# A change to a kernel

A Trainium2 kernel in raw Bass. Each change is traced through the code before it is run; then its result is given, and at the end why.

## The inputs

From the reference program:

~~~python
kernel_name = 'mk_decoder_preln_d1_seqx_r8_404d3a'
~~~

The reference program's inputs, by name, type and shape:

~~~text
x: float32 [4, 256, 256]
ctx_2048: float32 [4, 256, 256]
L0_attn_w_qkv: float32 [768, 256]
L0_attn_w_o: float32 [256, 256]
L0_ffn_w1: float32 [1024, 256]
L0_ffn_b1: float32 [1024]
L0_ffn_w2: float32 [256, 1024]
L0_ffn_b2: float32 [256]
~~~

## The kernel

This version passes the check below. Parts that the changes do not touch are left out, as marked.

~~~python
from contextlib import ExitStack
import concourse.bass as bass
from concourse import mybir
ALU = mybir.AluOpType
ACT = mybir.ActivationFunctionType
AX = mybir.AxisListType
F32 = mybir.dt.float32
F32R = mybir.dt.float32r
BF16 = mybir.dt.bfloat16
P = 128
MAXROW = 96
NEG = -1.0e30
ROUND = 12582912.0
EPS_LN = 1e-5
EPS_RMS = 1e-6
EPS_Q = 1e-5
S_RING = 2
T_RING = 3
WARM_UP = 10
class Unit:
    def __init__(self, u, kind, b, c, heads, first):
        self.u, self.kind, self.b, self.c, self.heads, self.first = u, kind, b, c, heads, first
        self.end = first + heads
GEN_USES = {"q_w": 1, "k_w": 1, "v_w": 1, "wo_t": 1, "w1_t": 2, "w2_t": 3, "ctx_t": 1, "xt": 1, "q": 1, "k": 1, "v": 1,
            "max": 1, "den": 1, "spread": 1, "proj": 1, "turn1": 1, "up": 2, "turn2": 1, "down": 1}
def plan(B):
    units, first = [], 0
    for kind, heads in (("self", 8), ("cross", 4)):
        for b in range(B):
            for c in range(2):
                units.append(Unit(len(units), kind, b, c, heads, first))
                first += heads
    NU, n1 = len(units), 2 * B
    END = 8
    at = {}
    def put(u, point, *step):
        at.setdefault((u, point), []).append(step)
    for i in range(4):
        put(0, 2 * i + 1, "sign", 0, i)
        put(2, 2 * i + 1, "sign", 1, i)
    put(0, END, "wo_t", 0)
    put(1, 3, "w1_t", 0)
    put(3, 3, "w2_t", 0)
    for b in range(B):
        if b >= 1:
            put(2 * b - 3, 1 if b == 1 else 6, "xt", b)
            put(2 * b - 3, 3 if b == 1 else END, "q", b)
            put(2 * b - 3, 5 if b == 1 else END, "k", b)
            put(2 * b - 2, END, "v", b)
        put(2 * b + 3, 4, "proj", b)
        put(2 * b + 4, 2, "norm2", b)
    for b in range(B):
        for c in range(2):
            put(n1 - 2 + 2 * b + c, (4 if b == 0 else 0), "k2", b, c)
        if b >= 1:
            put(n1 - 2 + 2 * b, 0, "load2", b)
        put(2 * b + 4, END, "store2", b)
        put(max(2 * b + 5, n1 - 2 + b // 2 * 2), END, "q2", b)
        put(n1 - 2 + b, END, "ctx_t", b)
    for b in range(B):
        for c in range(2):
            v = n1 + 2 * b + c
            put(v + 2, END, "norm3", b, c)
            put(v + 3, 1, "codes", b, c)
            put(v + 3, 2, "turn1", b, c)
            put(v + 3, END, "up", b, c)
            put(v + 3, END, "gelu", b, c)
            put(v + 4, 2, "peak", b, c)
            put(v + 4, 3, "round", b, c)
            put(v + 5, 0, "codes2", b, c)
            put(v + 5, 1, "turn2", b, c)
            put(v + 5, 3, "down", b, c)
    slots = {}
    for u in range(-1, NU + 1):
        steps = []
        for i in range(8):
            steps.append(("head", i))
            if i == 0 and 0 <= u < NU:
                steps.append(("max", u, 1))
            if u + 1 < NU and i == units[u + 1].heads // 2:
                steps.append(("max", u + 1, 0))
            pace = 2 if u < n1 else 1
            if 0 <= u - 1 < NU and i % pace == pace - 1 and i // pace < 4:
                steps.append(("values", u - 1, i // pace))
                if i // pace == 3:
                    steps.append(("sums", u - 1))
            if i == 0 and 0 <= u - 2 < NU:
                steps.append(("den", u - 2))
            if i == 1 and 0 <= u - 2 < NU:
                steps.append(("spread", u - 2))
            steps += at.get((u, i), [])
        steps += at.get((u, END), [])
        slots[u] = steps
    slots[NU + 1] = []
    for name, back in [("den", 0), ("codes", 1), ("turn1", 1), ("codes2", 3), ("spread", 0), ("turn2", 3),
                       ("norm3", 0), ("up", 1), ("gelu", 1), ("down", 3), ("peak", 2), ("codes", 0), ("turn1", 0),
                       ("round", 2), ("codes2", 2), ("up", 0), ("gelu", 0), ("turn2", 2), ("peak", 1), ("down", 2),
                       ("round", 1), ("codes2", 1), ("turn2", 1), ("peak", 0), ("down", 1), ("round", 0),
                       ("codes2", 0), ("turn2", 0), ("down", 0)]:
        un = units[NU - 1 - back]
        slots[NU + 1].append((name, un.u) if name in ("den", "spread") else (name, un.b, un.c))
    start = [("q_w", 0), ("k_w", 0), ("xt", 0), ("q", 0), ("k", 0), ("v_w", 0), ("v", 0)]
    return units, start, slots
def decoder(nc, x, ctx, w_qkv, w_o, w1, b1, w2, b2, out, scratch):
    B, S, D = x.shape
    H, HD = 16, D // 16
    H2 = 8
    HD2 = S // H2
    INNER = w1.shape[0]
    C = S // P
    J = INNER // P
    SCALE1 = float(HD) ** -0.5
    SCALE2 = float(HD2) ** -0.5
    HC = H // 2
    R1, R2 = HD, HD2
    assert C == 2 and D == 2 * P and 3 * R2 == MAXROW and 3 * R1 <= MAXROW
    units, start, slots = plan(B)
    NU = len(units)
# ... lines 119 to 124 left out
    for step in steps_in_order:
        if step[0] == "proj":
            l_seq[(1, step[1], 0)] = len(l_seq) + 1
        if step[0] == "spread" and units[step[1]].kind == "cross":
            l_seq[(2, units[step[1]].b, units[step[1]].c)] = len(l_seq) + 1
    with ExitStack() as stack:
        def sb(name, shape, dt=F32):
            return stack.enter_context(nc.sbuf_tensor(name, shape, dt))
        def sem(name):
            return stack.enter_context(nc.semaphore(name))
        ps_s = stack.enter_context(nc.psum_tensor("ps_s", [P, S_RING, 512], F32))
        ps_t = stack.enter_context(nc.psum_tensor("ps_t", [P, T_RING, 512], F32))
        ps_v = stack.enter_context(nc.psum_tensor("ps_v", [P, 512], F32))
        ps_g = stack.enter_context(nc.psum_tensor("ps_g", [P, 2, 512], F32))
        xs = sb("xs", [P, B, C, D])
        ident = sb("ident", [P, P])
        identb = sb("identb", [P, P], BF16)
        identr = sb("identr", [P, P], F32R)
# ... lines 143 to 167 left out
        k_lo = sb("k_lo", [P, C, S], F32R)
        v_one = sb("v_one", [P, 2, C, H, 2, HD])
        q_st = sb("q_st", [P, 2, HC, C, S], F32R)
        k_st = sb("k_st", [P, 2, HC, C, S], F32R)
        mx = sb("mx", [P, 2, 8, 3])
        mx_late = sb("mx_late", [P, 2, 8])
        neg = sb("neg", [HC // 2, 2, S], F32R)
        probs = sb("probs", [P, 2, HC * 384])
        summed = sb("summed", [P, 2, 512])
        rec = sb("rec", [P, C, 8])
        attn = sb("attn", [P, C, P])
        rec_rows = attn
        ret = sb("ret", [P, S])
        attn_t = sb("attn_t", [P, 2, C, S])
        y2_hi = sb("y2_hi", [P, C, D], F32R)
        y2_lo = sb("y2_lo", [P, C, D], F32R)
        ctx_raw = sb("ctx_raw", [P, 2, C, D])
        ctx_t = sb("ctx_t", [P, B, 2, S])
        ctx_st = sb("ctx_st", [MAXROW, H2, D])
        def cross(st, b):
            return st[:, b // 2].rearrange("p (b h) c t -> p b (h c) t", b=2)[:, b % 2]
        def cross_free(eng, b):
            eng.wait_ge(s["t_full"], units[2 * (B - 2 + b // 2) + 1].end)
        y3_q = sb("y3_q", [P, C, D], BF16)
        y3_t = sb("y3_t", [P, 2, S], BF16)
        sc = sb("sc", [P, B, 16, C])
        hid = v_one[:].rearrange("p a c h o e -> p a (c h o e)")
        junk = sb("junk", [P, INNER], BF16)
        h_q = w_sign[:].rearrange("p (c i) -> p c i", c=C)
        h_m = w_raw[:, 0:INNER]
        y3 = w_raw[:, INNER:INNER + C * D].rearrange("p (c f) -> p c f", c=C)
        y3_m = w_raw[:, INNER + C * D:INNER + 2 * C * D].rearrange("p (c f) -> p c f", c=C)
        h_t = sb("h_t", [P, C, J, P], BF16)
        names = """x2b_ready x_in0 x_in1 x_in2 x_in3 wqkv_in wo_in w1_in w2_in bias_in
            const_ready const_step pads0_ready pads1_ready v_ones_ready mask_done sum_ready rec_ready mx_ready
            gen_full0 gen_full1 gen_free0 gen_free1
            s_full s_free t_full exp_done pv_full
              sign_done
            y1_ready  q_hi_ready  k_hi_ready  v_ready
             row_in0 row_in1
            var_ready rstd_ready y2_hi_ready y2_lo_ready k2_hi_ready k2_ready
             peak1_ready scale1_out  y3q_ready   gelu_done sq_done
            peak2_ready scale2_out round2_done hq_ready   out_stored
            dve_step act_step pool_step""".split()
        s = {name: sem(name) for name in names}
        for name in ("q_stacked", "k_stacked", "ctx_in", "ctx_st_in", "y2_out", "q2_in"):
            s[name] = [sem(f"{name}{b}") for b in range(B)]
        x_in = [s[f"x_in{b}"] for b in range(B)]
        row_in = [s["row_in0"], s["row_in1"]]
        gen_full = [s["gen_full0"], s["gen_full1"]]
        gen_free = [s["gen_free0"], s["gen_free1"]]
        def gen(piece, i=0):
            k = gen_of[piece + (i,)]
            return k, ps_g[:, k % 2, :]
        def wait_gen_free(eng, k):
            if k >= 2:
                eng.wait_ge(gen_free[k % 2], k // 2)
        def wait_gen_done(eng, piece, i=0):
            k = gen_of[piece + (i,)]
            eng.wait_ge(gen_free[k % 2], k // 2 + 1)
        def wait_gen_full(eng, k):
            eng.wait_ge(gen_full[k % 2], k // 2 + 1)
        def stack_tiles(un):
            tiles = []
            for i in range(un.heads):
                if un.kind == "self":
                    q = q_st[:, un.b % 2, i, un.c, :]
                    k = k_st[:, un.b % 2, i, un.c, :]
                else:
                    q = cross(q_st, un.b)[:, 4 * un.c + i, :]
                    k = cross(k_st, un.b)[:, 4 * un.c + i, :]
                tiles.append((q, k))
            return tiles
        def prob(un, i):
            w = 384 if un.kind == "self" else 512
            return probs[:, un.u % 2, i * w:(i + 1) * w]
        block = stack.enter_context(nc.Block())
        @block.sync
        def _(sp):
            def load_rows(b):
                if b >= 2:
                    wait_gen_done(sp, ("ctx_t", b - 2))
                sp.dma_start(ctx_raw[:, b % 2], ctx[b].rearrange("(c p) n -> p c n", p=P)).then_inc(s["ctx_in"][b], 16)
            def load_stack(b):
                if b >= 1:
                    sp.wait_ge(s["k2_ready"], C * b)
                for g in range(3):
                    sp.dma_start(ctx_st[R2 * g:R2 * (g + 1)],
                                 ctx[b].rearrange("(h d) n -> d h n", d=R2)).then_inc(s["ctx_st_in"][b], 16)
            def restack(b, name):
                if b >= 2:
                    sp.wait_ge(s["t_full"], units[2 * (b - 2) + 1].end)
                sp.wait_ge(s["pads0_ready" if b == 0 else "pads1_ready"], 2)
                hi, lo, rows, st, done = {"q": (q_hi, q_lo, (0, 1, 2), q_st, "q_stacked"),
                                          "k": (k_hi, k_lo, (0, 2, 1), k_st, "k_stacked")}[name]
                sp.wait_ge(s[name + "_hi_ready"], b + 1)
                for g, part in zip(rows, (hi, hi, lo)):
                    if part is lo:
                        wait_gen_done(sp, (name, b))
                    sp.dma_start(
                        st[R1 * g:R1 * (g + 1), b % 2].bitcast(F32), part[:].bitcast(F32)
                    ).then_inc(s[done][b], 16)
            def y2_store(b):
                sp.wait_ge(s["y2_hi_ready"], b + 1)
                sp.dma_start(scratch[b, 0].rearrange("(c p) f -> p c f", p=P),
                             y2_hi[:].bitcast(F32)).then_inc(s["y2_out"][b], 16)
                sp.wait_ge(s["y2_lo_ready"], b + 1)
                sp.dma_start(scratch[b, 1].rearrange("(c p) f -> p c f", p=P),
                             y2_lo[:].bitcast(F32)).then_inc(s["y2_out"][b], 16)
            def y2_stack(b):
                sp.wait_ge(s["y2_out"][b], 32)
                cross_free(sp, b)
                for g, part in enumerate((0, 0, 1)):
                    sp.dma_start(cross(q_st, b)[R2 * g:R2 * (g + 1)].bitcast(F32),
                                 scratch[b, part].rearrange("(h d) f -> d h f", d=R2)).then_inc(s["q2_in"][b], 16)
            def max_rows(un, half):
                wait_gen_done(sp, ("max", un.u, half))
                n = un.heads // 2
                if un.kind == "self":
                    dst = q_st[MAXROW:MAXROW + 1, un.b % 2, n * half:n * (half + 1), un.c, :]
                else:
                    at = 4 * un.c + n * half
                    dst = cross(q_st, un.b)[MAXROW:MAXROW + 1, at:at + n, :]
                sp.dma_start(dst.bitcast(F32), neg[0:n, half].bitcast(F32)).then_inc(row_in[half], 16)
            sp.dma_start(xs[:, 0], x[0].rearrange("(c p) f -> p c f", p=P)).then_inc(x_in[0], 16)
# ... lines 293 to 298 left out
            for step in steps_in_order:
                name, b = step[0], step[1]
                if name in ("q", "k"):
                    restack(b, name)
                if name == "k" and b == 0:
                    load_stack(0)
                    load_rows(0)
# ... lines 306 to 316 left out
                if name == "q2":
                    y2_stack(b)
                if name == "load2":
                    load_stack(b)
                if name == "ctx_t" and b + 2 < B:
                    load_rows(b + 2)
                if name == "down":
                    c = step[2]
                    wait_gen_done(sp, step)
                    sp.dma_start(out[b, c * P:(c + 1) * P, :], xs[:, b, c, :]).then_inc(s["out_stored"], 16)
            sp.wait_ge(s["out_stored"], 16 * B * C)
        @block.gpsimd
        def _(pool):
            steps = [0]
            def link(ins):
                steps[0] += 1
                ins.then_inc(s["pool_step"], 1)
                pool.wait_ge(s["pool_step"], steps[0])
            pool.memset(ident[:], 0.0).then_inc(s["const_step"], 1)
            pool.memset(expo[:, 0, :], -0.5)
            pool.memset(expo[:, 1, :], -1.0)
            pool.memset(ones[:], 1.0)
            pool.memset(ret[:, 0:P], 0.0).then_inc(s["const_step"], 1)
            pool.wait_ge(s["const_step"], 2)
            link(pool.affine_select(out=ident[:], in_=ident[:], compare_op=ALU.not_equal, fill=1.0, base=0,
                                    pattern=[[-1, P]], channel_multiplier=1))
            pool.tensor_copy(identb[:], ident[:])
            pool.tensor_copy(identr[:], ident[:])
            for c in range(C):
                last = pool.affine_select(out=mask[:, c, :], in_=ret[:, 0:P], compare_op=ALU.is_ge, fill=NEG, base=0,
                                          pattern=[[-1, P]], channel_multiplier=1)
            last.then_inc(s["const_ready"], 1)
            splits, roots, scaled = [0], [0], [0, 0]
            def lo_context(b, c):
                pool.wait_ge(s["k2_hi_ready"], C * b + c + 1)
                k2 = cross(k_st, b)[R2:2 * R2, 4 * c:4 * c + 4]
                pool.wait_ge(s["mask_done"], 4 * 2 * B)
                pool.wait_ge(s["y2_lo_ready"], splits[0])
                pool.wait_ge(s["rstd_ready"], roots[0])
                if scaled[0]:
                    pool.wait_ge(s["x2b_ready"], scaled[0])
                if scaled[1]:
                    pool.wait_ge(s["scale2_out"], scaled[1])
                pool.tensor_tensor(k2, ctx_st[R2:2 * R2, 4 * c:4 * c + 4], k2.bitcast(F32),
                                   ALU.subtract).then_inc(s["k2_ready"], 1)
                pool.wait_ge(s["k2_ready"], C * b + c + 1)
            def causal(un, i):
                pool.wait_ge(s["exp_done"], un.first + i + 1)
                p = probs[:, un.u % 2, (i - 1) * 384:(i + 1) * 384].rearrange("p (h w) -> p h w", h=2)[:, :, 0:2 * P]
                p = p.rearrange("p h (c m) -> p h c m", c=C)
                pool.affine_select(out=p, in_=p, compare_op=ALU.is_ge, fill=0.0, base=0,
                                   pattern=[[0, 2], [0, C], [1, P]], channel_multiplier=-1).then_inc(s["mask_done"], 1)
            def inverse_root(l, b, c=None):
                n = l_seq[(l, b, c or 0)]
                cs = slice(0, C) if c is None else slice(c, c + 1)
                pool.wait_ge(s["var_ready"], n)
                pool.tensor_tensor(rstd[:, l, b, cs], var_e[:, l, b, cs], expo[:, 0, cs], ALU.pow).then_inc(s["rstd_ready"], 1)
                roots[0] = n
            def quant_scale(b, c, peak, rms, w, g, a):
                v = sc[:, b, :, c:c + 1]
                link(pool.tensor_scalar(v[:, 4], v[:, peak], v[:, rms], EPS_Q, ALU.mult, ALU.max))
                link(pool.tensor_tensor(v[:, 5], v[:, 4], expo[:, 1, 0:1], ALU.pow))
                pool.tensor_scalar(v[:, a], v[:, 4], w_mean[:, w:w + 1], 1.0 / 127.0, ALU.mult, ALU.mult)
                return pool.tensor_scalar(v[:, g], v[:, 5], v[:, rms], 127.0, ALU.mult, ALU.mult)
            def norm3(b, c):
                v = sc[:, b, :, c:c + 1]
                r = rstd[:, 2, b, c:c + 1]
                pool.wait_ge(s["rstd_ready"], l_seq[(2, b, c)])
                link(pool.tensor_scalar(v[:, 3], mv[:, 2, b, c, 1:2], r, r, ALU.mult, ALU.mult))
                link(pool.tensor_scalar(v[:, 0], v[:, 3], EPS_RMS, float(D), ALU.add, ALU.mult))
                link(pool.tensor_tensor(v[:, 1], v[:, 0], expo[:, 0, 0:1], ALU.pow))
                if (b, c) == (0, 0):
                    wait_gen_done(pool, ("w2_t", 0), 2)
                    pool.wait_ge(s["bias_in"], 32)
                pool.wait_ge(s["peak1_ready"], C * b + c + 1)
                quant_scale(b, c, 2, 1, 0, 6, 9).then_inc(s["scale1_out"], 1)
                pool.tensor_tensor(xs[:, b, c, :], xs[:, b, c, :], b2_all[:], ALU.add).then_inc(s["x2b_ready"], 1)
                scaled[0] = C * b + c + 1
            for b in range(B):
                inverse_root(0, b)
                if b < 2:
                    link(pool.memset(k_st[:, b].bitcast(F32), 0.0))
                    link(pool.memset(k_st[MAXROW:MAXROW + 1, b].bitcast(F32), 1.0))
                    pool.sem_inc(s["pads0_ready" if b == 0 else "pads1_ready"], 1)
            for u in sorted(slots):
                for step in slots[u]:
                    name, b = step[0], step[1]
                    if name == "head" and 0 <= u < NU and units[u].kind == "self" and b % 2:
                        causal(units[u], b)
                    if name == "spread" and units[b].kind == "cross":
                        inverse_root(2, units[b].b, units[b].c)
                    if name == "k2" and b >= 1:
                        lo_context(b, step[2])
                    if name == "proj":
                        inverse_root(1, b)
                    if name == "norm2":
                        pool.wait_ge(s["y2_hi_ready"], b + 1)
                        if b >= 1:
                            pool.wait_ge(s["y2_out"][b - 1], 32)
                        pool.tensor_tensor(y2_lo[:], y2[:], y2_hi[:].bitcast(F32), ALU.subtract).then_inc(s["y2_lo_ready"], 1)
                        splits[0] = b + 1
                    if name == "norm3":
                        norm3(b, step[2])
                    if name == "peak":
                        c = step[2]
                        v = sc[:, b, :, c:c + 1]
                        pool.wait_ge(s["sq_done"], C * b + c + 1)
                        link(pool.tensor_scalar(v[:, 7], v[:, 10], EPS_RMS * INNER, None, ALU.add))
                        link(pool.tensor_tensor(v[:, 8], v[:, 7], expo[:, 0, 0:1], ALU.pow))
                        pool.wait_ge(s["peak2_ready"], C * b + c + 1)
                        quant_scale(b, c, 11, 8, 1, 12, 13).then_inc(s["scale2_out"], 1)
                        scaled[1] = C * b + c + 1
        @block.scalar
        def _(act):
            steps = [0]
            def link(ins):
                steps[0] += 1
                ins.then_inc(s["act_step"], 1)
                act.wait_ge(s["act_step"], steps[0])
            def sign(w, i):
                if i == 0:
                    act.wait_ge(s[("w1_in", "w2_in")[w]], 16)
                n = INNER * D // P // 4
                link(act.activation(w_sign[:, i * n:(i + 1) * n], w_raw[:, i * n:(i + 1) * n], ACT.Abs,
                                    accum_out=w_abs[:, i, w:w + 1]))
                act.activation(w_sign[:, i * n:(i + 1) * n], w_raw[:, i * n:(i + 1) * n],
                               ACT.Sign).then_inc(s["sign_done"], 1)
            def signs_turned(w, t_dst):
                for i in range(2):
                    k, tile = gen((w, 0), i)
                    wait_gen_full(act, k)
                    act.activation(t_dst(i), tile.bitcast(BF16).rearrange("p (j o) -> p j o", j=J),
                                   ACT.Copy).then_inc(gen_free[k % 2], 1)
            def projection(name):
                i = ("q_w", "k_w", "v_w").index(name)
# ... lines 452 to 455 left out
                if i < 2:
                    for f in range(2):
                        last = act.activation(dst[:, f].rearrange("p (c d h) -> p c h d", c=C, d=HD),
                                              src[:, f].rearrange("p (c h d) -> p c h d", c=C, d=HD), ACT.Copy)
                else:
                    last = act.activation(dst, src, ACT.Copy)
                last.then_inc(gen_free[k % 2], 1)
            def turned_rows(b):
                k, tile = gen(("xt", b))
                wait_gen_full(act, k)
                act.activation(x_t[:], tile.rearrange("p (f t) -> p f t", f=2), ACT.Copy).then_inc(gen_free[k % 2], 1)
            def high(b, name, hi, stacked, ready):
                k, tile = gen((name, b))
                wait_gen_full(act, k)
                if b >= 1:
                    act.wait_ge(s[stacked][b - 1], 48)
                act.activation(hi[:], tile.rearrange("p (c t) -> p c t", c=C), ACT.Copy).then_inc(s[ready], 1)
            def values_in(b):
                k, tile = gen(("v", b))
                wait_gen_full(act, k)
                if b >= 2:
                    act.wait_ge(s["pv_full"], 2 * b - 2)
                if b == 0:
                    act.wait_ge(s["v_ones_ready"], 1)
                act.activation(v_one[:, b % 2, :, :, 0, :], tile.rearrange("p (t h d) -> p t h d", t=C, d=HD),
                               ACT.Copy).then_inc(gen_free[k % 2], 1)
            def exp(un, i):
                if i == 0 and un.u >= 2:
                    act.wait_ge(s["pv_full"], un.u - 1)
                t = un.first + i
                act.wait_ge(s["t_full"], t + 1)
                src = ps_t[:, t % T_RING, P:512] if un.kind == "self" else ps_t[:, t % T_RING, :]
                act.activation(prob(un, i), src, ACT.Exp,
                               scale=SCALE1 if un.kind == "self" else SCALE2).then_inc(s["exp_done"], 1)
            def sums(un):
                act.wait_ge(s["pv_full"], un.u + 1)
                if un.u >= 2:
                    wait_gen_done(act, ("den" if units[un.u - 2].kind == "self" else "spread", un.u - 2))
                act.activation(summed[:, un.u % 2], ps_v[:], ACT.Copy).then_inc(s["sum_ready"], 1)
            def attended(un):
                k, tile = gen(("spread", un.u))
                wait_gen_full(act, k)
                if un.b >= 2:
                    wait_gen_done(act, ("proj", un.b - 2))
                act.activation(attn_t[:, un.b % 2, un.c, :], tile[:, 0:256], ACT.Copy).then_inc(gen_free[k % 2], 1)
            def gelu(b, c):
                for i in range(2):
                    wait_gen_done(act, ("up", b, c), i)
                act.activation(hid[:, c, :], hid[:, c, :], ACT.Gelu).then_inc(s["gelu_done"], 1)
                act.wait_ge(s["gelu_done"], C * b + c + 1)
                act.activation(junk[:], hid[:, c, :], ACT.Square,
                               accum_out=sc[:, b, 10, c:c + 1]).then_inc(s["sq_done"], 1)
                act.wait_ge(s["sq_done"], C * b + c + 1)
            def rounded(b, c):
                act.wait_ge(s["scale2_out"], C * b + c + 1)
                act.activation(hid[:, c, :], hid[:, c, :], ACT.Copy, scale=sc[:, b, 12, c:c + 1],
                               bias=ROUND).then_inc(s["round2_done"], 1)
            def turned_codes2(b, c):
                k, tile = gen(("turn2", b, c))
                wait_gen_full(act, k)
                act.activation(h_t[:, c], tile.bitcast(BF16).rearrange("p (j t) -> p j t", j=J),
                               ACT.Copy).then_inc(gen_free[k % 2], 1)
            def turned_codes(b, c):
                k, tile = gen(("turn1", b, c))
                wait_gen_full(act, k)
                act.activation(y3_t[:, :, c * P:(c + 1) * P], tile[:, 0:P].bitcast(BF16).rearrange("p (f t) -> p f t", f=2),
                               ACT.Copy).then_inc(gen_free[k % 2], 1)
            def rest(name, b):
                if name == "wo_t":
                    k, tile = gen((name, 0))
                    wait_gen_full(act, k)
                    act.activation(wo_t[:], tile.rearrange("p (e o) -> p e o", e=2), ACT.Copy).then_inc(gen_free[k % 2], 1)
                if name == "w1_t":
                    signs_turned("w1_t", lambda i: w1_t[:, i, :].rearrange("p (j o) -> p j o", j=J))
                if name == "w2_t":
                    signs_turned("w2_t", lambda i: w2_t[:, :, i * P:(i + 1) * P])
                    k, tile = gen((name, 0), 2)
                    wait_gen_full(act, k)
                    act.activation(w_mean[:], tile[:, 0:2], ACT.Copy, scale=1.0 / (INNER * D)).then_inc(gen_free[k % 2], 1)
                if name == "ctx_t":
                    k, tile = gen((name, b))
                    wait_gen_full(act, k)
                    act.activation(ctx_t[:, b], tile.rearrange("p (k t) -> p k t", k=2), ACT.Copy).then_inc(gen_free[k % 2], 1)
            for u, step in [(None, step) for step in start] + [(u, step) for u in sorted(slots) for step in slots[u]]:
                name, b = step[0], step[1]
                if name == "head" and 0 <= u < NU and b < units[u].heads:
                    exp(units[u], b)
                elif name == "sums":
                    sums(units[b])
                elif name == "spread" and units[b].kind == "self":
                    attended(units[b])
                elif name in ("q_w", "k_w", "v_w"):
                    projection(name)
                elif name == "xt":
                    turned_rows(b)
                elif name == "q":
                    high(b, "q", q_hi, "q_stacked", "q_hi_ready")
                elif name == "k":
                    high(b, "k", k_hi, "k_stacked", "k_hi_ready")
                elif name == "v":
                    values_in(b)
                elif name == "sign":
# ... lines 558 to 569 left out
        def _(dve):
            steps = [0]
            def link(ins):
                steps[0] += 1
                ins.then_inc(s["dve_step"], 1)
                dve.wait_ge(s["dve_step"], steps[0])
            def row_stats(l, b, c):
                return dve.bn_stats(stats[:, l, b, c, :], xs[:, b, c, :])
            def variance(l, b, c=None):
                for i in (range(C) if c is None else [c]):
                    last = dve.bn_aggr(mv[:, l, b, i, :], stats[:, l, b, i, :])
                link(last)
                cs = slice(0, C) if c is None else slice(c, c + 1)
                dve.tensor_scalar(var_e[:, l, b, cs], mv[:, l, b, cs, 1], EPS_LN, None, ALU.add).then_inc(s["var_ready"], 1)
            def normalise(l, b, dst, c=None):
                dve.wait_ge(s["rstd_ready"], l_seq[(l, b, c or 0)])
                for i in (range(C) if c is None else [c]):
                    last = dve.tensor_scalar(dst[:, i, :], xs[:, b, i, :], mv[:, l, b, i, 0:1],
                                             rstd[:, l, b, i:i + 1], ALU.subtract, ALU.mult)
                return last
            def norm1(b):
                if b >= 1:
                    wait_gen_done(dve, ("xt", b - 1))
                normalise(0, b, y1).then_inc(s["y1_ready"], 1)
            def low(b, name, hi, lo, stacked, ready):
                k, tile = gen((name, b))
                wait_gen_full(dve, k)
                dve.wait_ge(s[ready], b + 1)
                if b >= 1:
                    dve.wait_ge(s[stacked][b - 1], 48)
                dve.tensor_tensor(lo[:], tile.rearrange("p (c t) -> p c t", c=C), hi[:].bitcast(F32),
                                  ALU.subtract).then_inc(gen_free[k % 2], 1)
            def maximum(un, i):
# ... lines 603 to 611 left out
                if un.kind == "self" and i % 4 == 3:
                    dve.wait_ge(s["s_free"], h + 1)
                    of = slice(i - 3, i + 1)
                    dve.tensor_tensor(mx_late[:, un.u % 2, of], mx[:, un.u % 2, of, 1], mx[:, un.u % 2, of, 2],
                                      ALU.max).then_inc(s["mx_ready"], 1)
            def negated(un, half):
                k, tile = gen(("max", un.u, half))
                wait_gen_full(dve, k)
                if un.u >= 1:
                    dve.wait_ge(row_in[half], 16 * un.u)
                n = un.heads // 2
                dve.tensor_scalar(neg[0:n, half], tile[0:n, 0:256], -1.0, None, ALU.mult).then_inc(gen_free[k % 2], 1)
            def denominators(un):
# ... lines 625 to 628 left out
                if un.kind == "self":
# ... lines 630 to 632 left out
                    dve.tensor_tensor(attn[:].rearrange("p c (j g d) -> p (c j) g d", j=2, g=4), t5[:, :, :, 0, :],
                                      r.unsqueeze(3).to_broadcast([P, 2 * C, 4, HD]), ALU.mult).then_inc(gen_free[k % 2], 1)
                    return
                step = P // un.heads
# ... lines 637 to 639 left out
                dve.tensor_copy(rec_rows[:].rearrange("p c (h d) -> p c h d", d=step),
                                rec[:, :, 0:un.heads].unsqueeze(3).to_broadcast([P, C, un.heads, step])
                                ).then_inc(s["rec_ready"], 1)
            def attended(un):
                k, tile = gen(("spread", un.u))
                wait_gen_full(dve, k)
                dve.tensor_tensor(ret[:], tile[:, 0:256], summed[:, un.u % 2, 0:256], ALU.mult).then_inc(gen_free[k % 2], 1)
                wait_gen_done(dve, ("spread", un.u))
                link(dve.tensor_tensor(xs[:, un.b, un.c, :], xs[:, un.b, un.c, :], ret[:], ALU.add))
                link(row_stats(2, un.b, un.c))
                variance(2, un.b, un.c)
            def proj(b):
                k, tile = gen(("proj", b))
                wait_gen_full(dve, k)
                dve.tensor_tensor(xs[:, b], tile.rearrange("p (c f) -> p c f", c=C), xs[:, b],
                                  ALU.add).then_inc(gen_free[k % 2], 1)
                wait_gen_done(dve, ("proj", b))
                for c in range(C):
                    last = row_stats(1, b, c)
                link(last)
                variance(1, b)
            def norm2(b):
                if b >= 1:
                    dve.wait_ge(s["y2_lo_ready"], b)
                link(normalise(1, b, y2))
                if b >= 1:
                    dve.wait_ge(s["y2_out"][b - 1], 32)
                dve.tensor_copy(y2_hi[:], y2[:]).then_inc(s["y2_hi_ready"], 1)
            def split_context(b, c):
                dve.wait_ge(s["ctx_st_in"][b], 48)
                cross_free(dve, b)
                of = slice(4 * c, 4 * c + 4)
                k2 = cross(k_st, b)
                dve.tensor_copy(k2[0:MAXROW, of], ctx_st[:, of]).then_inc(s["k2_hi_ready"], 1)
                if b == 0:
                    dve.wait_ge(s["k2_hi_ready"], C * b + c + 1)
                    dve.tensor_tensor(k2[R2:2 * R2, of], ctx_st[R2:2 * R2, of], k2[R2:2 * R2, of].bitcast(F32),
                                      ALU.subtract).then_inc(s["k2_ready"], 1)
            def norm3(b, c):
                link(normalise(2, b, y3, c))
                dve.tensor_reduce(sc[:, b, 2, c:c + 1], y3[:, c, :], AX.X, ALU.max,
                                  apply_absolute_value=True).then_inc(s["peak1_ready"], 1)
            def codes(b, c):
                dve.wait_ge(s["scale1_out"], C * b + c + 1)
                link(dve.tensor_scalar(y3_m[:, c, :], y3[:, c, :], sc[:, b, 6, c:c + 1], ROUND, ALU.mult, ALU.add))
                dve.tensor_scalar(y3_q[:, c, :], y3_m[:, c, :], -ROUND, None, ALU.add).then_inc(s["y3q_ready"], 1)
            def up(b, c):
                if (b, c) == (0, 0):
                    dve.wait_ge(s["bias_in"], 32)
                if b >= 1:
                    dve.wait_ge(s["hq_ready"], C * b + c - 1)
                for i in range(2):
                    k, tile = gen(("up", b, c), i)
                    wait_gen_full(dve, k)
                    dve.scalar_tensor_tensor(out=hid[:, c, i * 512:(i + 1) * 512], in0=tile, scalar=sc[:, b, 9, c:c + 1],
                                             in1=b1_all[:, i * 512:(i + 1) * 512], op0=ALU.mult,
                                             op1=ALU.add).then_inc(gen_free[k % 2], 1)
            def peak(b, c):
                dve.wait_ge(s["gelu_done"], C * b + c + 1)
                dve.tensor_reduce(sc[:, b, 11, c:c + 1], hid[:, c, :], AX.X, ALU.max,
                                  apply_absolute_value=True).then_inc(s["peak2_ready"], 1)
            def codes2(b, c):
                dve.wait_ge(s["round2_done"], C * b + c + 1)
                dve.tensor_scalar(h_q[:, c, :], hid[:, c, :], -ROUND, None, ALU.add).then_inc(s["hq_ready"], 1)
            def down(b, c):
                k, tile = gen(("down", b, c))
                wait_gen_full(dve, k)
                dve.wait_ge(s["x2b_ready"], C * b + c + 1)
                dve.scalar_tensor_tensor(out=xs[:, b, c, :], in0=tile[:, 0:D], scalar=sc[:, b, 13, c:c + 1],
                                         in1=xs[:, b, c, :], op0=ALU.mult, op1=ALU.add).then_inc(gen_free[k % 2], 1)
            def first_norm(b):
                dve.wait_ge(x_in[b], 16)
                for c in range(C):
                    last = row_stats(0, b, c)
                link(last)
                variance(0, b)
            dve.memset(q_st[:, 0].bitcast(F32), 0.0).then_inc(s["pads0_ready"], 1)
            first_norm(0)
            norm1(0)
            dve.memset(v_one[:], 1.0).then_inc(s["v_ones_ready"], 1)
            for b in range(1, B):
                first_norm(b)
            for u, step in [(None, step) for step in start] + [(u, step) for u in sorted(slots) for step in slots[u]]:
                name, b = step[0], step[1]
                if name == "head" and u + 1 < NU and b < units[u + 1].heads:
                    maximum(units[u + 1], b)
                if name == "max":
                    negated(units[b], step[2])
                if name == "den":
                    denominators(units[b])
                if name == "spread" and units[b].kind == "cross":
                    attended(units[b])
                if name == "q":
                    low(b, "q", q_hi, q_lo, "q_stacked", "q_hi_ready")
                if name == "k":
                    low(b, "k", k_hi, k_lo, "k_stacked", "k_hi_ready")
                    if b == 0:
                        dve.memset(q_st[:, 1].bitcast(F32), 0.0).then_inc(s["pads1_ready"], 1)
                    if b + 1 < B:
                        norm1(b + 1)
                if name == "proj":
                    proj(b)
                if name == "norm2":
                    norm2(b)
                if name == "k2":
                    split_context(b, step[2])
                if name == "norm3":
                    norm3(b, step[2])
                if name == "codes":
                    codes(b, step[2])
                if name == "up":
                    up(b, step[2])
                if name == "peak":
                    peak(b, step[2])
                if name == "codes2":
                    codes2(b, step[2])
                if name == "down":
                    down(b, step[2])
        @block.tensor
        def _(pe):
            def turns(piece, i, blocks, idn=ident):
                k, tile = gen(piece, i)
                wait_gen_free(pe, k)
                if idn is identb:
                    tile = tile.bitcast(BF16)
                at = 0
                for src, rows in blocks:
                    last = pe.transpose(tile[0:rows, at:at + P], src, idn[:])
                    at += P
                last.then_inc(gen_full[k % 2], 1)
            def products(piece, i, groups):
                k, tile = gen(piece, i)
                wait_gen_free(pe, k)
                for a, e, terms in groups:
                    for j, (lhs, rhs) in enumerate(terms):
                        last = pe.matmul(tile[:, a:e], lhs, rhs, start=(j == 0), stop=(j == len(terms) - 1))
                last.then_inc(gen_full[k % 2], 1)
            def turned_rows(b):
                pe.wait_ge(s["y1_ready"], b + 1)
                turns(("xt", b), 0, [(y1[:, c, f * P:(f + 1) * P], P) for f in range(2) for c in range(C)])
            def projected(name, b, i):
                wait_gen_done(pe, ("xt", b))
                if b == 0:
                    wait_gen_done(pe, (name + "_w", 0))
                products((name, b), 0, [
                    (c * S, (c + 1) * S, [(wqkv_t[:, f, i * D + c * P:i * D + (c + 1) * P], x_t[:, f, :]) for f in range(2)])
                    for c in range(C)])
            def values_in(b):
                if b == 0:
                    wait_gen_done(pe, ("v_w", 0))
                products(("v", b), 0, [
                    (c * D, (c + 1) * D, [(x_t[:, f, c * P:(c + 1) * P], wqkv_t[:, f, 2 * D:3 * D]) for f in range(2)])
                    for c in range(C)])
            def scores(un, i):
# ... lines 794 to 798 left out
                for m in range(2):
                    keys = k[:, 0:P].unsqueeze(1).to_broadcast([P, 2, P]) if un.kind == "self" and m == 0 else k[:, :]
                    last = pe.matmul(tile[:, m * 256:(m + 1) * 256], q[:, m * P:(m + 1) * P], keys,
                                     start=(m == 0), stop=(un.kind == "cross" and m == 1), skip_group_check=True)
# ... lines 803 to 806 left out
            def scores_t(un, i):
                t = un.first + i
                q, k = stack_tiles(un)[i]
                if t >= T_RING:
                    pe.wait_ge(s["exp_done"], t - T_RING + 1)
                tile = ps_t[:, t % T_RING, :]
                for n in ((1, 0) if un.kind == "self" else (0, 1)):
                    a = (1 - n) * 256 if un.kind == "self" else n * 256
                    last = pe.matmul(tile[:, a:a + 256], k[:, n * P:(n + 1) * P], q[:, :], start=True, stop=True)
                last.then_inc(s["t_full"], 1)
            def denominators(un):
                pe.wait_ge(s["sum_ready"], un.u + 1)
                if un.kind == "self":
                    turns(("den", un.u), 0, [(summed[:, un.u % 2, j * 256 + c * P:j * 256 + (c + 1) * P], P)
                                             for c in range(C) for j in range(2)])
                else:
                    turns(("den", un.u), 0, [(summed[:, un.u % 2, 256 + c * P:256 + (c + 1) * P], P) for c in range(C)])
            def spread(un):
                if un.kind == "self":
                    wait_gen_done(pe, ("den", un.u))
                    turns(("spread", un.u), 0, [(attn[:, c, :], P) for c in range(C)])
                else:
                    pe.wait_ge(s["rec_ready"], un.u - 2 * B + 1)
                    turns(("spread", un.u), 0, [(rec_rows[:, c, :], P) for c in range(C)])
            def values(un, i):
                if i == 0:
                    if un.kind == "self":
                        pe.wait_ge(s["mask_done"], (un.u + 1) * 4)
                    else:
                        pe.wait_ge(s["exp_done"], un.end)
                    if un.u >= 1:
                        pe.wait_ge(s["sum_ready"], un.u)
                j, n = divmod(i, 2)
                o = 256 * j
# ... lines 841 to 900 left out
            def head(u, i):
# ... lines 902 to 915 left out
                if nx and i < nx.heads:
                    scores(nx, i)
            pe.wait_ge(s["const_ready"], 1)
            for i in range(WARM_UP):
                pe.matmul(ps_t[:, 0, 0:C * P], identr[:], mask[:], start=True, stop=True)
            pe.wait_ge(s["wqkv_in"], 16)
            for u, step in [(None, step) for step in start] + [(u, step) for u in sorted(slots) for step in slots[u]]:
# ... lines 923 to 927 left out
                elif name == "max":
# ... lines 929 to 931 left out
                    if un.kind == "self":
                        pe.wait_ge(s["mx_ready"], 2 * b + step[2] + 1)
                        turns(step, 0, [(mx[:, b % 2, of, 0], n), (mx_late[:, b % 2, of], n)])
                    else:
# ... lines 936 to 956 left out
_INS = ["x", "ctx_2048", "L0_attn_w_qkv", "L0_attn_w_o", "L0_ffn_w1", "L0_ffn_b1", "L0_ffn_w2", "L0_ffn_b2"]
def kernel(**inputs):
# ... lines 959 to 963 left out
    for name in _INS:
        a = np.ascontiguousarray(inputs[name])
        arrays[f"in_{name}"] = a
        args.append(nc.dram_tensor(f"in_{name}", a.shape, mybir.dt.from_np(a.dtype), kind="ExternalInput").ap())
    shape = inputs["x"].shape
    out = nc.dram_tensor("out", shape, F32, kind="ExternalOutput").ap()
    scratch = nc.dram_tensor("scratch", (shape[0], 2) + tuple(shape[1:]), F32, kind="Internal").ap()
# ... lines 971 to 974 left out
~~~

## The check

Each version is built for the chip and then run in the instruction-level simulator with its race detector on. The run must end, and the outputs must be finite and agree with the reference within bounds. A version can fail by a data race, a semaphore race, a deadlock, NaN or inf, wrong values, a read of memory that it has not written, or a refusal by the build. The simulator fills memory that was never written with NaN and refuses most reads of bytes that still belong to an earlier tile. The race detector takes semaphore waits and drains, with what follows from them, as order. Queue order serves between TensorE's matmuls and transposes, except in the row-tile case below; on another engine it does not order a compute instruction's write after an earlier compute instruction's read, whatever the distance. It also counts as data races, when nothing orders them, two engines on one PSUM bank and 32-partition quadrant, reads included; two matmuls from different row tiles of one tiling mode into one bank and quadrant; and two Pool instructions in which different Q7 cores both read or both write the same 16 partitions, the cores being counted from each operand's start partition. A wait on an engine's compute instruction covers its earlier compute instructions. Most reads of SBUF or PSUM bytes last written under another tensor's name are refused, padding included.

## Change 1, to the kernel above

~~~diff
--- before.py
+++ after.py
@@ -43,9 +43,9 @@
     put(3, 3, "w2_t", 0)
     for b in range(B):
         if b >= 1:
-            put(2 * b - 3, 1 if b == 1 else 6, "xt", b)
-            put(2 * b - 3, 3 if b == 1 else END, "q", b)
-            put(2 * b - 3, 5 if b == 1 else END, "k", b)
+            put(2 * b - 3, 3 if b == 1 else 6, "xt", b)
+            put(2 * b - 3, 5 if b == 1 else END, "q", b)
+            put(2 * b - 3, 7 if b == 1 else END, "k", b)
             put(2 * b - 2, END, "v", b)
         put(2 * b + 3, 4, "proj", b)
         put(2 * b + 4, 2, "norm2", b)
@@ -53,7 +53,7 @@
         for c in range(2):
             put(n1 - 2 + 2 * b + c, (4 if b == 0 else 0), "k2", b, c)
         if b >= 1:
-            put(n1 - 2 + 2 * b, 0, "load2", b)
+            put(n1 - 3 + 2 * b, END, "load2", b)
         put(2 * b + 4, END, "store2", b)
         put(max(2 * b + 5, n1 - 2 + b // 2 * 2), END, "q2", b)
         put(n1 - 2 + b, END, "ctx_t", b)
@@ -77,7 +77,7 @@
             steps.append(("head", i))
             if i == 0 and 0 <= u < NU:
                 steps.append(("max", u, 1))
-            if u + 1 < NU and i == units[u + 1].heads // 2:
+            if u + 1 < NU and i == units[u + 1].heads // 2 - (u < 0):
                 steps.append(("max", u + 1, 0))
             pace = 2 if u < n1 else 1
             if 0 <= u - 1 < NU and i % pace == pace - 1 and i // pace < 4:
@@ -199,7 +199,7 @@
         y3_m = w_raw[:, INNER + C * D:INNER + 2 * C * D].rearrange("p (c f) -> p c f", c=C)
         h_t = sb("h_t", [P, C, J, P], BF16)
         names = """x2b_ready x_in0 x_in1 x_in2 x_in3 wqkv_in wo_in w1_in w2_in bias_in
-            const_ready const_step pads0_ready pads1_ready v_ones_ready mask_done sum_ready rec_ready mx_ready
+            const_ready const_step q_pads0_ready q_pads1_ready k_pads0_ready k_pads1_ready zeros_ready ident_ready v_ones_ready mask_done sum_ready rec_ready mx_ready
             gen_full0 gen_full1 gen_free0 gen_free1
             s_full s_free t_full exp_done pv_full
               sign_done
@@ -257,7 +257,7 @@
             def restack(b, name):
                 if b >= 2:
                     sp.wait_ge(s["t_full"], units[2 * (b - 2) + 1].end)
-                sp.wait_ge(s["pads0_ready" if b == 0 else "pads1_ready"], 2)
+                sp.wait_ge(s[f"{name}_pads{b % 2}_ready"], 1)
                 hi, lo, rows, st, done = {"q": (q_hi, q_lo, (0, 1, 2), q_st, "q_stacked"),
                                           "k": (k_hi, k_lo, (0, 2, 1), k_st, "k_stacked")}[name]
                 sp.wait_ge(s[name + "_hi_ready"], b + 1)
@@ -336,10 +336,12 @@
             pool.memset(expo[:, 0, :], -0.5)
             pool.memset(expo[:, 1, :], -1.0)
             pool.memset(ones[:], 1.0)
-            pool.memset(ret[:, 0:P], 0.0).then_inc(s["const_step"], 1)
-            pool.wait_ge(s["const_step"], 2)
-            link(pool.affine_select(out=ident[:], in_=ident[:], compare_op=ALU.not_equal, fill=1.0, base=0,
-                                    pattern=[[-1, P]], channel_multiplier=1))
+            pool.memset(ret[:, 0:P], 0.0).then_inc(s["zeros_ready"], 1)
+            pool.wait_ge(s["const_step"], 1)
+            pool.wait_ge(s["zeros_ready"], 1)
+            pool.affine_select(out=ident[:], in_=ident[:], compare_op=ALU.not_equal, fill=1.0, base=0,
+                               pattern=[[-1, P]], channel_multiplier=1).then_inc(s["ident_ready"], 1)
+            pool.wait_ge(s["ident_ready"], 1)
             pool.tensor_copy(identb[:], ident[:])
             pool.tensor_copy(identr[:], ident[:])
             for c in range(C):
@@ -392,12 +394,13 @@
                 quant_scale(b, c, 2, 1, 0, 6, 9).then_inc(s["scale1_out"], 1)
                 pool.tensor_tensor(xs[:, b, c, :], xs[:, b, c, :], b2_all[:], ALU.add).then_inc(s["x2b_ready"], 1)
                 scaled[0] = C * b + c + 1
-            for b in range(B):
+            pool.memset(v_one[:], 1.0).then_inc(s["v_ones_ready"], 1)
+            inverse_root(0, 0)
+            link(pool.memset(k_st[:, 1].bitcast(F32), 0.0))
+            link(pool.memset(k_st[MAXROW:MAXROW + 1, 1].bitcast(F32), 1.0))
+            pool.sem_inc(s["k_pads1_ready"], 1)
+            for b in range(1, B):
                 inverse_root(0, b)
-                if b < 2:
-                    link(pool.memset(k_st[:, b].bitcast(F32), 0.0))
-                    link(pool.memset(k_st[MAXROW:MAXROW + 1, b].bitcast(F32), 1.0))
-                    pool.sem_inc(s["pads0_ready" if b == 0 else "pads1_ready"], 1)
             for u in sorted(slots):
                 for step in slots[u]:
                     name, b = step[0], step[1]
@@ -536,6 +539,9 @@
                     k, tile = gen((name, b))
                     wait_gen_full(act, k)
                     act.activation(ctx_t[:, b], tile.rearrange("p (k t) -> p k t", k=2), ACT.Copy).then_inc(gen_free[k % 2], 1)
+            act.wait_ge(s["ident_ready"], 1)
+            act.activation(k_st[:, 0].rearrange("p h c t -> p (h c t)"),
+                           ident[:, MAXROW:MAXROW + 1].to_broadcast([P, HC * C * S]), ACT.Copy).then_inc(s["k_pads0_ready"], 1)
             for u, step in [(None, step) for step in start] + [(u, step) for u in sorted(slots) for step in slots[u]]:
                 name, b = step[0], step[1]
                 if name == "head" and 0 <= u < NU and b < units[u].heads:
@@ -713,12 +719,11 @@
                     last = row_stats(0, b, c)
                 link(last)
                 variance(0, b)
-            dve.memset(q_st[:, 0].bitcast(F32), 0.0).then_inc(s["pads0_ready"], 1)
+            dve.memset(q_st[:, 0].bitcast(F32), 0.0).then_inc(s["q_pads0_ready"], 1)
             first_norm(0)
             norm1(0)
-            dve.memset(v_one[:], 1.0).then_inc(s["v_ones_ready"], 1)
-            for b in range(1, B):
-                first_norm(b)
+            dve.memset(q_st[:, 1].bitcast(F32), 0.0).then_inc(s["q_pads1_ready"], 1)
+            first_norm(1)
             for u, step in [(None, step) for step in start] + [(u, step) for u in sorted(slots) for step in slots[u]]:
                 name, b = step[0], step[1]
                 if name == "head" and u + 1 < NU and b < units[u + 1].heads:
@@ -733,10 +738,11 @@
                     low(b, "q", q_hi, q_lo, "q_stacked", "q_hi_ready")
                 if name == "k":
                     low(b, "k", k_hi, k_lo, "k_stacked", "k_hi_ready")
-                    if b == 0:
-                        dve.memset(q_st[:, 1].bitcast(F32), 0.0).then_inc(s["pads1_ready"], 1)
                     if b + 1 < B:
                         norm1(b + 1)
+                    if b == 0:
+                        for later in range(2, B):
+                            first_norm(later)
                 if name == "proj":
                     proj(b)
                 if name == "norm2":
~~~

### Trace

1. The diff, in order.
 - `plan`: for b=1, `xt`/`q`/`k` move in slot -1 from points 1/3/5 to 3/5/7. This changes the gen numbering (`ps_g` banks, `gen_full`, `gen_free`).
 - `load2` moves from slot n1-2+2b point 0 to slot n1-3+2b END (`ctx_st`).
 - `max(0,0)` moves in slot -1 from i=4 to i=3.
 - `pads*_ready` split into `q_pads*`/`k_pads*`; `zeros_ready` and `ident_ready` are new.
 - `restack` waits for 1 on its own pad semaphore.
 - Pool: the constant waits are reshaped. Pool takes the `v_one` memset and keeps only `k_st[:, 1]`.
 - ACT fills `k_st[:, 0]` from an `ident` column.
 - DVE: the `q_st[:, 1]` memset is earlier, `first_norm(2)` and `first_norm(3)` come after `norm1(1)` in step `k(0)`, and the `v_one` memset is gone.

2. Pool constants. `const_step` now gets one increment (ident memset) and is waited at 1. `zeros_ready` gets one increment (the `ret` memset) and is waited at 1. The second wait covers the `expo` and `ones` memsets issued between. The in-place `affine_select` of `ident` raises `ident_ready`, and Pool waits for it before `identb` and `identr` are copied. The mask selects read `ret` after the zeros wait. `link` starts from 0 with its own `pool_step`; one fewer link shifts increments and waits together. Neither new semaphore has a second incrementer. The constants hold.

3. Does ACT's fill give the old bytes? Old: zeros with 1.0 in row 96. New: `ident[:, 96:97]` is 1.0 at partition 96 and 0 elsewhere, broadcast to HC*C*S = 8*2*256 = 4096 elements. The output `k_st[:, 0]` flattened is also 4096 contiguous elements, 16 KiB per partition. The operands are SBUF float32 in and F32R out, which ACT's other Copy instructions also produce. 0 and 1 survive any rounding. A source step of 0 is an ordinary later-dimension step along the partition. `act.wait_ge(s["ident_ready"], 1)` precedes the read, and nothing printed rewrites `ident`.

4. Who touches `k_st[:, 0]` next? `restack(0, "k")` waits `k_pads0_ready` at 1 before its three DMAs into rows 0 to 47. The fill is ACT's only increment of it. PE's reads follow those DMAs, although its stacked waits lie in left-out lines. `split_context` writes rows 0:96 much later, after `t_full` 48. For b=2, `k_pads0` is already 1 and `t_full` guards the reuse. Row 96 stays 1.0.

5. `k_st[:, 1]` on Pool: the full memset is linked, then row 96 is linked. The second starts at partition 96, so Q7 core 0 writes what core 6 wrote; the check demands that these two be ordered by a wait or an explicit drain, and `link` supplies the wait. `sem_inc` of `k_pads1_ready` follows the second wait. `restack(1, "k")` waits for 1.

6. `q_st` pads: DVE memsets [:, 0] first with `q_pads0_ready`, and [:, 1] after `norm1(0)` with `q_pads1_ready`. Each has one increment, waited at 1 by the matching restack. Neither memset follows any reader. `max_rows(0,0)` writes row 96 of half 0; SP has already passed the `q_pads0` wait in `restack(0,"q")`.

7. `v_one` on Pool: the memset covers everything and raises `v_ones_ready`. ACT `values_in(0)` waits 1 before its write; for b=1 ACT has that wait behind it. PE's `values` reads the ones after `mask_done`, which Pool raises later than the memset. DVE's later writes to the `hid` alias follow `gen_full` from PE, so a chain Pool → PE → DVE replaces the former same-engine order. ACT's gelu follows `up`'s gen_free. Ordered.

8. Norm order. `var_ready` increments on DVE: first_norm(0)=1, (1)=2, then inside step `k(0)` (2)=3, (3)=4. Pool: `inverse_root(0,0)`, k memsets, then b=1,2,3. Is there a cycle? `norm1(1)` waits for rstd of b=1, which needs `var_ready` 2, already issued, and Pool memsets that wait on nothing foreign. Afterwards DVE issues variances 3 and 4 without needing Pool, and Pool consumes them. `norm1(2)` at `k(1)` (slot -1, point 7) needs rstd 3 and `xt(1)` freed, placed at point 3. No cycle. `y1` reuse is still guarded by `wait_gen_done(dve, ("xt", b - 1))`. The numbering in `l_seq` for l=0 is partly left out, but order 0,1,2,3 is unchanged.

9. `max(0,0)` at i=3: are heads 0..3 all ready? In slot -1 point 3, `("head", 3)` is first. PE issues `scores(nx, 3)`. DVE runs `maximum(units[0], 3)`, whose i%4==3 branch writes `mx_late[:, 0, 0:4]` and raises `mx_ready` to 1. PE's transpose waits 2*0+0+1 = 1. DVE's `negated` follows in its own order. The reduce body and score waits are left out, but the tail waits `s_free` h+1, and no printed requirement on head 4 appears.

10. Does the row DMA collide with scores that read all 128 partitions of `q_st`? It writes only heads 0:4, c=0. Its chain is DVE maximum 3 → `mx_ready` → PE → gen_free → SP, so scores 0..3 were finished. Heads 4..7 use other tiles. For u≥0 the point is unchanged, and cross keeps i=2.

11. gen ring with new positions: point 3 max(0,0), xt(1); point 5 q(1); point 7 k(1); slot 0 point 0 max(0,1). All engines walk the same list, PE waits `gen_free` k//2 for piece k-2, and each piece has one freeing instruction. SP order becomes max_rows(0,0), restack q1, restack k1; none needs a later SP action. `x_t` is overwritten by ACT at xt(1) after PE's gen_full, later than the v(0) matmuls. v(1) at slot 0 END still precedes xt(2) at slot 1 point 6.

12. `load2`, n1=8: b=1,2,3 at slots 7, 9, 11 END; previously slots 8, 10, 12 point 0. It waits `k2_ready` 2, 4, 6. k2(0,1) is at slot 7 point 4, k2(1,1) at slot 9 point 0, k2(2,1) at slot 11 point 0, all earlier in the common order. SP then holds q2(1), q2(2), q2(3) behind it at the same ENDs; their data serve cross units 10, 12 and 14, after those k2 steps. For slot 7, DVE needs `ctx_st_in[0]` and `t_full` 48, both long met. No cycle.

13. Overwriting `ctx_st` early: `k2_ready` C*b means the low subtraction of both halves is complete. Pool's waited on `k2_hi_ready`, so DVE's read is finished too; for b=0 both reads are DVE's. The next `split_context(b, 0)` waits `ctx_st_in[b]` 48. Covered.

14. Space does not grow, and only a handful of semaphores is added. The unseen SP lines carrying the x loads are unchanged.

15. No fault follows from the printed lines. The riskiest new access is ACT's broadcast fill of `k_st[:, 0]`, closed by the `ident_ready` wait before it and `k_pads{b % 2}_ready` in `restack`. Next is max(0,0) one head earlier, closed by the `mx_ready` increment at i=3. The forecast is a pass, with residual doubt in the left-out PE head and scores lines.

Verdict before the run: it passes the check (chance of passing: 90 in 100).

### Result

The version passed the check.

## Why change 1 passed

A near version failed with a data race:

~~~text
RaceCondition: Serialization hazard (Pool instruction with Q7 core 6 writing SBUF partitions 96-111 then Pool instruction with Q7 core 0 writing SBUF partitions 96-111): the earlier instruction is Pool instruction #16 and engine Pool is only synchronized with Pool instructions through #11 when the current instruction issues; two Q7 cores both reading, or both writing, the same 16 SBUF partitions at the same time can corrupt data and hang the Pool engine (seen on trn2 hardware). Make the Pool engine wait for the earlier instruction's completion before it issues the current one.
Earlier instruction:
[cut]
~~~

From that version to this one (the hunks that bear on the fault; one other is left out):

~~~diff
--- before.py
+++ after.py
@@ -340,6 +340,7 @@
             pool.wait_ge(s["const_step"], 1)
             pool.wait_ge(s["zeros_ready"], 1)
-            link(pool.affine_select(out=ident[:], in_=ident[:], compare_op=ALU.not_equal, fill=1.0, base=0,
-                                    pattern=[[-1, P]], channel_multiplier=1))
+            pool.affine_select(out=ident[:], in_=ident[:], compare_op=ALU.not_equal, fill=1.0, base=0,
+                               pattern=[[-1, P]], channel_multiplier=1).then_inc(s["ident_ready"], 1)
+            pool.wait_ge(s["ident_ready"], 1)
             pool.tensor_copy(identb[:], ident[:])
             pool.tensor_copy(identr[:], ident[:])
@@ -395,7 +396,4 @@
                 scaled[0] = C * b + c + 1
             pool.memset(v_one[:], 1.0).then_inc(s["v_ones_ready"], 1)
-            pool.wait_ge(s["k_zeros_ready"], 1)
-            link(pool.memset(k_st[MAXROW:MAXROW + 1, 0].bitcast(F32), 1.0))
-            pool.sem_inc(s["k_pads0_ready"], 1)
             inverse_root(0, 0)
             link(pool.memset(k_st[:, 1].bitcast(F32), 0.0))
@@ -542,8 +540,7 @@
                     wait_gen_full(act, k)
                     act.activation(ctx_t[:, b], tile.rearrange("p (k t) -> p k t", k=2), ACT.Copy).then_inc(gen_free[k % 2], 1)
-            act.wait_ge(s["zeros_ready"], 1)
-            zeros = ret[:, 0:P].unsqueeze(1).to_broadcast([P, HC * C * S // P, P])
-            act.activation(k_st[:, 0].rearrange("p h c t -> p (h c t)").rearrange("p (n t) -> p n t", t=P), zeros,
-                           ACT.Copy).then_inc(s["k_zeros_ready"], 1)
+            act.wait_ge(s["ident_ready"], 1)
+            act.activation(k_st[:, 0].rearrange("p h c t -> p (h c t)"),
+                           ident[:, MAXROW:MAXROW + 1].to_broadcast([P, HC * C * S]), ACT.Copy).then_inc(s["k_pads0_ready"], 1)
             for u, step in [(None, step) for step in start] + [(u, step) for u in sorted(slots) for step in slots[u]]:
                 name, b = step[0], step[1]
~~~

The easiest place to break was Pool's row memset starting at partition 96. Cores are counted from the operand's start partition, so core 0 writes 96-111 there, while a full-height memset uses core 6 on the same partitions. The message states the rule: Pool must wait for the earlier instruction's completion first.

The near version issued `pool.memset(v_one[:], 1.0)`, then a wait on `k_zeros_ready`, which ACT raises, then `link(pool.memset(k_st[MAXROW:MAXROW + 1, 0]...))`. ACT's signal says nothing about Pool's own memset. The last printed Pool self-wait was the linked `affine_select` of `ident`. Instruction #16 is likely the `v_one` memset, and the sync through #11 likely comes from that link.

The passing version removes the row memset for half 0. ACT writes the zeros and the 1.0 in row 96 together from `ident[:, MAXROW:MAXROW + 1]`, after `ident_ready`, and raises `k_pads0_ready`, which `restack` awaits.

The start-96 memset that remains, on half 1, follows `link(pool.memset(k_st[:, 1].bitcast(F32), 0.0))`. That link's wait covers the full memset and, by the check's rule that a wait covers earlier instructions, the `v_one` memset too.

The trace in hindsight. The forecast was right. Step 5 decided it: it named core 0 against core 6 and the `link` between the two half-1 memsets. It did not list the `v_one` memset as an earlier full-height write, nor say that the same wait covers it; step 7 treated `v_one` only as data. Step 3 closed the `ident` column's values.

Steps 4, 9 and 15 leaned on left-out PE lines, and step 8 on partly left-out numbering; each said so. The pass settles, for the simulator, the earlier `max` for unit 0, the moved `load2`, and the broadcast source of ACT's fill. Nothing was run on a chip.

To carry over. When memsets move to or within Pool, check each one starting at a nonzero partition against every earlier Pool write not yet waited for, counting cores from the start partition; a wait on another engine's signal need not cover Pool's own writes.
